# A change to a kernel

A Trainium2 kernel in raw Bass. Each change is traced through the code before it is run; then its result is given, and at the end why.

## The inputs

From the reference program:

~~~python
kernel_name = 'mk_xattn_seq_d4_seqx_r4_3cdad0'
~~~

The reference program's inputs, by name, type and shape:

~~~text
x: float32 [2, 1024, 256]
ctx_1024: float32 [2, 77, 256]
mask_BxS2_bf1: bool [2, 77]
mask_BxS_ik0: int32 [2, 1024]
L0_xattn_Wq: float32 [256, 256]
L0_xattn_Wk: float32 [256, 256]
L0_xattn_Wv: float32 [256, 256]
L0_xattn_Wo: float32 [256, 256]
L0_xattn_g_q: float32 [256]
L0_xattn_g_c: float32 [256]
L0_xattn_g_out: float32 [256]
L1_xattn_Wq: float32 [256, 256]
L1_xattn_bq: float32 [256]
L1_xattn_Wk: float32 [256, 256]
L1_xattn_bk: float32 [256]
L1_xattn_Wv: float32 [256, 256]
L1_xattn_bv: float32 [256]
L2_xattn_Wq: float32 [256, 256]
L2_xattn_bq: float32 [256]
L2_xattn_Wk: float32 [256, 256]
L2_xattn_bk: float32 [256]
L2_xattn_Wv: float32 [256, 256]
L2_xattn_bv: float32 [256]
L2_xattn_Wo: float32 [256, 256]
L2_xattn_bo: float32 [256]
L2_xattn_W1: float32 [256, 1024]
L2_xattn_b1: float32 [1024]
L2_xattn_W2: float32 [1024, 256]
L2_xattn_b2: float32 [256]
L3_xattn_ln1_g: float32 [256]
L3_xattn_ln1_b: float32 [256]
L3_xattn_ln2_g: float32 [256]
L3_xattn_ln2_b: float32 [256]
L3_xattn_ln3_g: float32 [256]
L3_xattn_ln3_b: float32 [256]
L3_xattn_a1_wq: float32 [256, 256]
L3_xattn_a1_wk: float32 [256, 256]
L3_xattn_a1_wv: float32 [256, 256]
L3_xattn_a1_wo: float32 [256, 256]
L3_xattn_a1_bo: float32 [256]
L3_xattn_a2_wq: float32 [256, 256]
L3_xattn_a2_wk: float32 [256, 256]
L3_xattn_a2_wv: float32 [256, 256]
L3_xattn_a2_wo: float32 [256, 256]
L3_xattn_a2_bo: float32 [256]
L3_xattn_ff_w1: float32 [256, 2048]
L3_xattn_ff_b1: float32 [2048]
L3_xattn_ff_w2: float32 [1024, 256]
L3_xattn_ff_b2: float32 [256]
L3_xattn_d_q1: float32 [1]
L3_xattn_d_k1: float32 [1]
L3_xattn_d_v1: float32 [1]
L3_xattn_d_w1: float32 [1]
L3_xattn_d_q2: float32 [1]
L3_xattn_d_k2: float32 [1]
L3_xattn_d_v2: float32 [1]
L3_xattn_d_w2: float32 [1]
~~~

## The kernel

This version passes the check below. Parts that the changes do not touch are left out, as marked.

~~~python
from contextlib import ExitStack
import concourse.bass as bass
from concourse import mybir
ALU = mybir.AluOpType
ACT = mybir.ActivationFunctionType
F32 = mybir.dt.float32
F16 = mybir.dt.float16
BF16 = mybir.dt.bfloat16
I32 = mybir.dt.int32
U8 = mybir.dt.uint8
AX = mybir.AxisListType.X
P = 128
B, S, D, H, M = 2, 1024, 256, 16, 77
# ... lines 14 to 18 left out
CT = 4
R = CT * P
NCH = T // CT
CB = NCH // B
# ... lines 23 to 34 left out
COLS = ["L0_xattn_g_q", "L0_xattn_g_c", "L1_xattn_bq", "L1_xattn_bk", "L2_xattn_bq", "L2_xattn_bk",
        "L3_xattn_ln1_g", "L3_xattn_ln1_b", "L3_xattn_ln2_g", "L3_xattn_ln2_b", "L3_xattn_ln3_g", "L3_xattn_ln3_b"]
COL_B1 = len(COLS)
COL_FB1 = COL_B1 + F2 // D
NCOL = COL_FB1 + F3 // D
ROWS = ["L0_xattn_g_out", "L1_xattn_bv", "L2_xattn_bv", "L2_xattn_bo", "L2_xattn_b2",
        "L3_xattn_a1_bo", "L3_xattn_a2_bo", "L3_xattn_ff_b2"]
DELTAS = ["L3_xattn_d_q1", "L3_xattn_d_k1", "L3_xattn_d_v1", "L3_xattn_d_w1",
# ... lines 43 to 47 left out
def program(nc, a, out, scratch):
    with ExitStack() as ctx:
        def sb(name, shape, dt=F32):
            return ctx.enter_context(nc.sbuf_tensor(name, shape, dt))
        def ps(name, shape, dt=F32):
            return ctx.enter_context(nc.psum_tensor(name, shape, dt))
        def sem(name):
            return ctx.enter_context(nc.semaphore(name))
        X = sb("X", [P, T, D])
# ... lines 57 to 59 left out
        W = {n: spare[:, i * DC * D:(i + 1) * DC * D].rearrange("p (k n) -> p k n", k=DC) for i, n in enumerate(WEIGHTS[0:8])}
# ... lines 61 to 67 left out
        rows = {n: sb("row_" + n, [P, D]) for n in ROWS}
        delta = sb("delta", [P, 8])
# ... lines 70 to 73 left out
        vecs = sb("vecs", [NCOL, D])
        cols = sb("cols", [P, DC, NCOL])
# ... lines 76 to 81 left out
        keep_i = sb("keep_i", [T, P], I32)
        keep_r = sb("keep_r", [T, P])
        kmask_u = sb("kmask_u", [P, B, M], U8)
        kmask = sb("kmask", [P, B, M])
# ... lines 86 to 113 left out
        AT1 = sb("AT1", [P, DC, R])
        QT = sb("QT", [P, DC, R])
        GL = QT
        vt = QT[0:M, 0, :]
        def stage(u):
            return (QT[:], AT1[:], QTr[:].rearrange("p (k j) c q -> p k (j c q)", k=2))[u // 2][:, u % 2, :]
        E = sb("E", [P, 2, H * M])
        ET_space = sb("ET", [P, NG, G * P])
        ET = ET_space[0:M]
        ET16 = ET.rearrange("p g n -> p (g n)").bitcast(BF16)[:, 0:NG * G * P].rearrange("p (g n) -> p g n", g=NG)
        mx = sb("mx", [P, 2, H])
        mx3 = sb("mx3", [P, 2, H])
        sm = sb("sm", [P, 2, H])
        rec = sb("rec", [P, 2, H])
        on = sb("on", [P, D])
        OT = sb("OT", [P, DC, P])
        junk = XT[:, 0, :].rearrange("p (i d) -> p i d", i=2)
        ss = sb("ss", [P, T])
        ssz = sb("ssz", [P, T])
        bst = sb("bst", [P, 2, 6])
        mvt = sb("mvt", [P, 2, 2])
        mv = [sb(f"mv{i}", [P, T, 2]) for i in range(3)]
        ms = [sb(f"ms{i}", [P, T]) for i in range(5)]
        rstd = [sb(f"rstd{i}", [P, T]) for i in range(5)]
        et_all = ET_space[:].rearrange("p g n -> p (g n)")
        QM = et_all[:, 0:S].bitcast(BF16).rearrange("p (h q) -> p h q", h=H)
        PT = et_all[:, S:2 * S].bitcast(BF16).rearrange("p (i n) -> p i n", i=2)
        EX = spare.rearrange("p (i n) -> p i n", i=SAB)
        E4 = [E[:, 0, :], E[:, 1, :], spare[:, 0:H * M], spare[:, H * M:2 * H * M]]
        e_all = E[:].rearrange("p i n -> p (i n)")
        RN = e_all[:, 0:SAB * S // 2].bitcast(F16).rearrange("p (i n) -> p i n", i=SAB)
        nmx = sb("nmx", [P, 2])
        nms = sb("nms", [P, 2])
        rsum = sb("rsum", [P, SAB])
        rrec = sb("rrec", [P, SAB])
        rfac = sb("rfac", [P, SAB])
        SP = ps("SP", [P, NG, 512])
        TP = ps("TP", [P, 2, 512])
        MP = ps("MP", [P, 2, 512])
        TP16 = [TP[:, i, :].bitcast(F16) for i in range(2)]
        KV_BANKS = [MP, TP]
        WT_BANKS = [TP[:, 0, :], MP[:, 0, :], MP[:, 1, :]]
        block = ctx.enter_context(nc.Block())
        names = {}
        def sm_(name):
            if name not in names:
                names[name] = sem(name)
            return names[name]
        xrow = a["x"].rearrange("b s d -> (b s) d").rearrange("(t p) d -> p t d", p=P)
        orow = out.rearrange("b s d -> (b s) d").rearrange("(t p) d -> p t d", p=P)
        srow = scratch.rearrange("b m q -> b (m q)").rearrange("b (t p d) -> b p t d", p=P, d=D)
        def col(name, k):
            c = COLS.index(name) if isinstance(name, str) else name
            return cols[:, k, c:c + 1]
        s_in = {n: sm_("in_" + n) for n in ("ctx", "small", "kmask", "kv0", "kv", "wq1", "w0", "x", "w2", "wbig", "w3", "mask")}
        class Cross:
            def __init__(self, i, wq, wo, qcol, kb):
                self.i, self.wq, self.wo, self.kb = i, wq, wo, kb
                self.quant = i == 3
            SHARED = ("xn", "xtp", "xt", "qp", "q", "sp", "mx", "sub", "sum", "pr", "rn", "exp", "vc", "trp", "et", "pv", "ot")
            def s(self, name):
                return sm_(f"att_{name}" if name in self.SHARED else f"l{self.i}_{name}")
            def k(self, t):
                return self.i * T + t
        AHEAD = 2
        def row(x, t):
            if isinstance(t, int):
                return x[:, t, :]
            return x[:, bass.ds(t, 1), :].rearrange("p o d -> p (o d)")
        def one(x, t):
            return x[:, t:t + 1] if isinstance(t, int) else x[:, bass.ds(t, 1)]
        def tiles(eng, emit):
            for t in range(CT):
                emit(t, t)
            with eng.Fori(1, NCH - 1) as n:
                for r in range(CT):
                    emit(n * CT + r, r)
            for t in range(T - CT, T):
                emit(t, t % CT)
        def within(t, off):
            return not isinstance(t, int) or 0 <= t + off < T
        def neighbour(chain, c, t, r, off):
            if isinstance(t, int):
                c, u = c + (t + off) // T, (t + off) % T
                return (chain[c], u, u % CT) if 0 <= c < len(chain) else None
            return chain[c], t + off, (r + off) % CT
        L0 = Cross(0, W["L0_xattn_Wq"], W["L0_xattn_Wo"], None, KB[0])
        L1 = Cross(1, WT["L1_xattn_Wq"], None, None, KB[1])
        L2 = Cross(2, W["L2_xattn_Wq"], W["L2_xattn_Wo"], None, KB[0])
        L3 = Cross(3, W["L3_xattn_a2_wq"], W["L3_xattn_a2_wo"], None, KB3)
        CHAIN = [L0, L1, L2]
        @block.sync
        def _(sp):
# ... lines 207 to 222 stand in the diff
            sp.dma_start(W2, a["L2_xattn_W2"].rearrange("(k p) n -> p k n", p=P)).then_inc(s_in["w2"], 16)
            for n in WEIGHTS[13:]:
                sp.dma_start(W[n][:], a[n].rearrange("(k p) n -> p k n", p=P)).then_inc(s_in["w3"], 16)
            for c in range(NCH):
                b, h = c // CB, c % CB
                sp.wait_ge(L1.s("ot"), L1.k(CT * (c + 1)))
                sp.dma_start(scratch[b].rearrange("(k p) q -> p k q", p=P)[:, :, h * R:(h + 1) * R], AT1[:]).then_inc(sm_("at_out"), 16)
                if h == CB - 1:
                    sp.wait_ge(sm_("at_out"), 16 * (c + 1))
                    sp.dma_start(A2[:, b * TB:(b + 1) * TB, :], srow[b]).then_inc(sm_("a2_in"), 16)
            sp.wait_ge(sm_("m_yp"), T)
            sp.dma_start(FW1, a["L3_xattn_ff_w1"].rearrange("(k p) n -> p k n", p=P)).then_inc(s_in["wbig"], 16)
            for c in range(NCH):
                sp.wait_ge(sm_("f_x"), CT * (c + 1))
                sp.dma_start(orow[:, c * CT:(c + 1) * CT, :], X[:, c * CT:(c + 1) * CT, :]).then_inc(sm_("stored"), 16)
            sp.wait_ge(sm_("stored"), 16 * NCH)
        @block.gpsimd
        def _(pool):
            g = nc.gpsimd
            g.memset(ident[:], 0.0).then_inc(sm_("id0"), 1)
            g.memset(ident16[:], 0.0).then_inc(sm_("id0"), 1)
            g.memset(head_of[:], 1.0).then_inc(sm_("id0"), 1)
            pool.wait_ge(sm_("id0"), 3)
            for m in (ident, ident16):
                g.affine_select(out=m[:], in_=m[:], compare_op=ALU.not_equal, fill=1.0, base=0,
                                pattern=[[-1, P]], channel_multiplier=1).then_inc(sm_("ident"), 1)
            g.affine_select(out=head_of[:], in_=head_of[:], compare_op=ALU.is_ge, fill=0.0, base=0,
                            pattern=[[-HD, HH]], channel_multiplier=1).then_inc(sm_("ho"), 1)
            pool.wait_ge(sm_("ho"), 1)
            g.affine_select(out=head_of[:], in_=head_of[:], compare_op=ALU.is_ge, fill=0.0, base=HD - 1,
                            pattern=[[HD, HH]], channel_multiplier=-1).then_inc(sm_("ho"), 1)
            g.memset(cst[:, 0:T], -0.5).then_inc(sm_("cst"), 1)
            g.memset(cst[:, T:T + 1], ROUND).then_inc(sm_("cst"), 1)
            g.memset(ones16[:], 1.0).then_inc(sm_("cst"), 1)
            g.memset(VC[:], 0.0).then_inc(sm_("cst"), 1)
            g.memset(VC16[:], 0.0).then_inc(sm_("cst"), 1)
            pool.wait_ge(sm_("cst"), 5)
            pool.wait_ge(sm_("css"), B)
            g.tensor_scalar(crs[:], css[:], 1.0 / D, 1e-6, ALU.mult, ALU.add).then_inc(sm_("crs"), 1)
            pool.wait_ge(sm_("crs"), 1)
            g.tensor_tensor(crs[:], crs[:], cst[0:M, 0:B], ALU.pow).then_inc(sm_("crs"), 1)
            def powers(ready, count, i, src, mean, eps, t0=0, t1=T):
                pool.wait_ge(ready, count)
                g.tensor_scalar(ms[i][:, t0:t1], src[:, t0:t1], mean, eps, ALU.mult, ALU.add)
                g.drain()
                g.tensor_tensor(rstd[i][:, t0:t1], ms[i][:, t0:t1], cst[:, t0:t1], ALU.pow).then_inc(sm_("rstd"), 1)
            def probabilities(L, t, r):
                e = E4[r].rearrange("p (h m) -> p h m", h=H)
                pool.wait_ge(L.s("pr"), L.k(t) + 1)
                if L.quant and within(t, -2):
                    pool.wait_ge(L.s("trp"), (L.k(t) - 1) * NG)
                mm = g.tensor_tensor(e, e, rec[:, r % 2, :].unsqueeze(2).broadcast_to((P, H, M)), ALU.mult)
# ... lines 275 to 319 left out
        def _(pe):
            pe.wait_ge(sm_("ident"), 2)
            pe.wait_ge(s_in["small"], 16 * (len(COLS) + 2))
            for k in range(DC):
                pe.transpose(SP[:, 3, k * NCOL:(k + 1) * NCOL], vecs[:, k * P:(k + 1) * P], ident[0:NCOL, 0:NCOL])
            pe.wait_ge(s_in["ctx"], 16)
# ... lines 326 to 355 left out
            def other_layers():
                pe.wait_ge(s_in["kv"], 16 * 6)
                pe.wait_ge(s_in["wq1"], 16)
                pe.wait_ge(sm_("kt"), 2)
                pe.wait_ge(sm_("vv"), 1)
                for i, n in enumerate(("L1_xattn_Wq", "L1_xattn_Wk", "L1_xattn_Wv")):
# ... lines 362 to 377 left out
            pe.wait_ge(s_in["kv0"], 32)
            keys_and_values(0)
            pe.wait_ge(s_in["w0"], 32)
# ... lines 381 to 385 left out
            def query_projection(L, t, half):
                if L is L2 and half == 0 and isinstance(t, int) and t == 0:
                    pe.wait_ge(s_in["w2"], 64)
# ... lines 389 to 397 left out
            def scores(L, t, r, half):
# ... lines 399 to 414 left out
                if half:
                    mm.then_inc(L.s("sp"), 1)
            def heads_of(g):
                return [g // 2 * HH + 2 * q + g % 2 for q in range(G)]
            def e_transposes(L, t, r, g):
# ... lines 420 to 422 left out
                for q, h in enumerate(heads_of(g)):
# ... lines 424 to 426 left out
            def values(L, t, r, g):
# ... lines 428 to 432 left out
                for q, h in enumerate(heads_of(g)):
# ... lines 434 to 500 left out
            def chunks(emit):
                emit(0)
                with pe.Fori(1, NCH - 1) as n:
                    emit(n)
                emit(NCH - 1)
            cross(CHAIN)
            def mlp_chunk(n):
# ... lines 508 to 516 left out
                if not (isinstance(n, int) and n == NCH - 1):
# ... lines 518 to 522 left out
            pe.wait_ge(s_in["w3"], 16 * len(WEIGHTS[13:]))
            pe.wait_ge(sm_("m_x"), T)
            def qkv_chunk(n):
# ... lines 526 to 541 left out
                if not (isinstance(n, int) and n == NCH - 1):
# ... lines 543 to 545 left out
            pe.wait_ge(sm_("a_rd"), 6 * NCH)
            pe.wait_ge(sm_("a_q"), 6 * NCH)
# ... lines 548 to 581 left out
                pe.wait_ge(sm_("sa_ot"), t + 1)
                for k in range(DC):
                    mm = pe.matmul(MP[:, 1, 0:D], OT[:, k, :], W["L3_xattn_a1_wo"][:, k, :], start=k == 0, stop=k == DC - 1)
                mm.then_inc(sm_("sa_yp"), 1)
            def sa_tile(b, t, before):
                for h in range(H):
                    sa_scores(b, t, h)
                    if before is not None:
                        if h == 6:
                            sa_out_transposes(t - 1)
                        if h == 9:
                            sa_out_projection(t - 1)
                    if h >= 3:
                        sa_transposes(t, h - 3)
                    elif before is not None:
                        sa_transposes(t - 1, h - 3 + H)
                    if h >= 4:
                        sa_values(b, t, h - 4)
                    elif before is not None:
                        sa_values(before, t - 1, h - 4 + H)
            for b in range(B):
                sa_tile(b, b * TB, b - 1 if b else None)
                with pe.Fori(b * TB + 1, (b + 1) * TB) as t:
                    sa_tile(b, t, b)
            for h in range(H, H + 4):
                if h < H + 3:
                    sa_transposes(T - 1, h - 3)
                sa_values(B - 1, T - 1, h - 4)
            sa_out_transposes(T - 1)
            sa_out_projection(T - 1)
            pe.wait_ge(sm_("sa_x"), T)
            cross([L3])
            pe.wait_ge(s_in["wbig"], 16)
            def ff_chunk(n):
                pe.wait_ge(sm_("f_xt"), DC * (n + 1))
                if isinstance(n, int) and n == 0:
                    pe.wait_ge(L3.s("z"), T)
                for f in range(F2 // P):
                    for half in (1, 0):
                        if not isinstance(n, int) or n or f >= 2:
                            pe.wait_ge(sm_("f_h" if half == 0 else "f_g"), n * (F2 // P) + f - 1)
                        for k in range(DC):
                            mm = pe.matmul(SP[:, 2 * (f % 2) + half, :], FW1[:, k, half * F2 + f * P:half * F2 + (f + 1) * P], XT[:, k, :],
                                           start=k == 0, stop=k == DC - 1)
                        mm.then_inc(sm_("f_hp"), 1)
                if not (isinstance(n, int) and n == NCH - 1):
                    chunk_transposes(sm_("f_xn"), n + 2, sm_("f_xtp"))
                pe.wait_ge(sm_("f_h"), (n + 1) * (F2 // P))
                mlp_out(n, W["L3_xattn_ff_w2"], sm_("f_x"), sm_("f_yp"))
            chunk_transposes(sm_("f_xn"), 1, sm_("f_xtp"))
            chunks(ff_chunk)
# ... lines 633 to 648 stand in the diff
            act.wait_ge(sm_("cT_p"), 1)
            s.activation(cols[:].rearrange("p k n -> p (k n)"), SP[:, 3, 0:DC * NCOL], ACT.Copy).then_inc(sm_("cols"), 1)
            s.activation(cT[:].rearrange("p k n -> p (k n)"), MP[:, 0, 0:DC * B * M], ACT.Copy).then_inc(sm_("cT"), 1)
            act.wait_ge(sm_("cols"), 1)
            act.wait_ge(sm_("cT_p"), 2)
            for k in range(DC):
                s.activation(cnT[:, k, :], MP[:, 1, k * B * M:(k + 1) * B * M], ACT.Copy, scale=col("L0_xattn_g_c", k)).then_inc(sm_("cT"), 1)
            act.wait_ge(sm_("cst"), 5)
            def evacuate_keys(i):
                act.wait_ge(sm_("kt_p"), i + 1)
                for h in range(DC):
                    src = KV_BANKS[i % 2][:, 0, h * B * M:(h + 1) * B * M]
                    if i == 0:
                        mm = s.activation(KT[i][:, h, :], src, ACT.Copy)
                    elif i == 3:
                        mm = s.activation(KT[i][:, h, :], src, ACT.Identity, scale=inv[:, 5:6], bias=cst[:, T:T + 1])
                    else:
                        mm = s.activation(KT[i][:, h, :], src, ACT.Relu if i == 1 else ACT.Identity, bias=col(f"L{i}_xattn_bk", h))
                    mm.then_inc(sm_("kt"), 1)
            def square_input(t):
                if t >= 2:
                    act.wait_ge(sm_("ss"), t - 1)
                s.activation(junk[:, t % 2, :], X[:, t, :], ACT.Square, accum_out=ss[:, t:t + 1]).then_inc(sm_("ss"), 1)
            def other_layers():
                for i, dst in enumerate((WT["L1_xattn_Wq"], W["L1_xattn_Wk"], W["L1_xattn_Wv"])):
                    act.wait_ge(sm_("wt_p"), i + 1)
                    s.activation(dst[:].rearrange("p k n -> p (k n)"), WT_BANKS[i], ACT.Copy).then_inc(sm_("wt"), 1)
                act.wait_ge(s_in["x"], 16 * NCH)
                for t in range(TB, T):
                    square_input(t)
                evacuate_keys(1)
                evacuate_keys(2)
                act.wait_ge(sm_("inv"), 1)
                evacuate_keys(3)
                act.wait_ge(sm_("keep_p"), 1)
                s.activation(keep[:], MP[:, 0, 0:T], ACT.Copy).then_inc(sm_("keep"), 1)
            evacuate_keys(0)
            def evacuate_xt(ready, ready_n, done, scale=None, bias=None):
                act.wait_ge(ready, ready_n)
                for k in range(DC):
                    if scale is None:
                        mm = s.activation(XT[:, k, :], TP[:, k, :], ACT.Copy)
                    elif bias is None:
                        mm = s.activation(XT[:, k, :], TP[:, k, :], ACT.Copy, scale=col(scale, k))
                    else:
                        mm = s.activation(XT[:, k, :], TP[:, k, :], ACT.Identity, scale=col(scale, k), bias=col(bias, k))
                    mm.then_inc(done, 1)
            def evacuate_input(L, t):
                act.wait_ge(L.s("xtp"), L.k(t) + 1)
                for k in range(DC):
                    src = TP[:, 1, k * P:(k + 1) * P]
                    if L.i == 0:
                        mm = s.activation(XTt[:, k, :], src, ACT.Copy, scale=col("L0_xattn_g_q", k))
                    elif L.i == 3:
                        mm = s.activation(XTt[:, k, :], src, ACT.Identity, scale=col("L3_xattn_ln2_g", k), bias=col("L3_xattn_ln2_b", k))
                    elif k == 0:
                        mm = s.activation(XTt[:].rearrange("p k n -> p (k n)"), TP[:, 1, 0:DC * P], ACT.Copy)
                mm.then_inc(L.s("xt"), 1)
            def evacuate_queries(L, t, r):
                act.wait_ge(L.s("qp"), L.k(t) + 1)
                for h in range(DC):
                    src, dst = SP[:, 3, h * P:(h + 1) * P], QTr[:, r, h, :]
                    if L.i == 0:
                        if h == 0:
                            mm = s.activation(QTr[:, r], SP[:, 3, 0:DC * P].rearrange("p (k n) -> p k n", k=DC), ACT.Copy)
                    elif L.i == 3:
                        if h == 0:
                            mm = s.activation(QTr[:, r], SP[:, 3, 0:DC * P].rearrange("p (k n) -> p k n", k=DC), ACT.Identity,
                                              scale=inv[:, 4:5], bias=cst[:, T:T + 1])
                    else:
                        mm = s.activation(dst, src, ACT.Relu if L.i == 1 else ACT.Identity, bias=col(f"L{L.i}_xattn_bq", h))
                mm.then_inc(L.s("qe" if L.quant else "q"), 1)
            def evacuate_output(L, t, r):
                act.wait_ge(L.s("pv"), L.k(t) + 1)
                src = MP[:, 0, 0:DC * P].rearrange("p (k n) -> p k n", k=DC)
                if L.i != 1:
                    s.activation(OT[:], src, ACT.Copy, scale=out_scale[:, 1:2] if L.quant else 1.0).then_inc(L.s("ot"), 1)
                    return
                if r == 0 and within(t, -CT):
                    act.wait_ge(sm_("at_out"), t * (16 // CT))
                s.activation(AT1[:, :, r * P:(r + 1) * P], src, ACT.Copy).then_inc(L.s("ot"), 1)
            def exponentials(L, t, r):
                act.wait_ge(L.s("sub"), L.k(t) + 1)
                scale = one(keep, t) if L.i == 1 else {0: SCALE, 2: SCALE, 3: sim_scale[:, 1:2]}[L.i]
                s.activation(E4[r], E4[r], ACT.Exp, scale=scale).then_inc(L.s("exp"), 1)
            def square(t, r):
                if within(t, -2):
                    act.wait_ge(sm_("ssz"), t - 1)
                act.wait_ge(L0.s("z"), t + 1)
                s.activation(junk[:, r % 2, :], row(X, t), ACT.Square, accum_out=one(ssz, t)).then_inc(sm_("ssz"), 1)
            def cross(chain):
                for t in range(AHEAD + 1):
                    evacuate_input(chain[0], t)
                    evacuate_queries(chain[0], t, t)
                for t in range(AHEAD - 1):
                    exponentials(chain[0], t, t)
                if chain is CHAIN:
                    other_layers()
                def tile(c, t, r):
                    L = chain[c]
                    ahead, fresh, before, done = (neighbour(chain, c, t, r, off) for off in (AHEAD - 1, AHEAD + 1, -1, -2))
                    if ahead:
                        exponentials(*ahead)
                    if before:
                        evacuate_output(*before)
                    if fresh:
                        evacuate_input(*fresh[:2])
                    for g in range(NG):
                        act.wait_ge(L.s("trp"), L.k(t) * NG + g + 1)
                        if L.quant:
                            s.activation(ET16[:, g, :], TP16[g % 2][0:M, 0:G * P], ACT.Copy, bias=-HROUND).then_inc(L.s("et"), 1)
                        else:
                            s.activation(ET[:, g, :], TP[0:M, g % 2, :], ACT.Copy).then_inc(L.s("et"), 1)
                        if g == 2 and fresh:
                            evacuate_queries(*fresh)
                    if done and done[0] is L0:
                        square(*done[1:])
# ... lines 766 to 772 stand in the diff
            act.wait_ge(sm_("ssz"), T)
            def act_chunks(emit):
                emit(0)
                with act.Fori(1, NCH - 1) as n:
                    emit(n)
                emit(NCH - 1)
            def mlp_chunk(n):
                for f in range(F2 // P):
                    act.wait_ge(sm_("m_hp"), n * (F2 // P) + f + 1)
                    s.activation(hT[:, f, :], SP[:, f % 4, :], ACT.Gelu_apprx_tanh, bias=col(COL_B1 + f // DC, f % DC)).then_inc(sm_("m_h"), 1)
                if not (isinstance(n, int) and n == NCH - 1):
                    evacuate_xt(sm_("m_xtp"), n + 2, sm_("m_xt"))
            evacuate_xt(sm_("m_xtp"), 1, sm_("m_xt"))
            act_chunks(mlp_chunk)
            def qkv_chunk(n):
                for u in range(3 * DC):
                    act.wait_ge(sm_("a_p"), n * 6 + u + 1)
                    if not isinstance(n, int) or n:
                        act.wait_ge(sm_("a_q"), n * 6 + u - 5)
                    bank = SP[:, u, :] if u < 4 else MP[:, u - 4, :]
                    s.activation(stage(u), bank, ACT.Identity, scale=inv[:, u // DC:u // DC + 1], bias=cst[:, T:T + 1]).then_inc(sm_("a_rd"), 1)
                if not (isinstance(n, int) and n == NCH - 1):
                    evacuate_xt(sm_("a_xtp"), n + 2, sm_("a_xt"), "L3_xattn_ln1_g", "L3_xattn_ln1_b")
            evacuate_xt(sm_("a_xtp"), 1, sm_("a_xt"), "L3_xattn_ln1_g", "L3_xattn_ln1_b")
            act_chunks(qkv_chunk)
            def sa_exponentials(t, h):
                k = t * H + h
                act.wait_ge(sm_("sa_nms"), k + 1)
                if not (isinstance(t, int) and k < SAB):
                    act.wait_ge(sm_("sa_rn"), k - SAB + 1)
                s.activation(EX[:, h % SAB, :], SP[:, 2 * (h % 2):2 * (h % 2) + 2, :].rearrange("p a n -> p (a n)"), ACT.Exp,
                             bias=nms[:, h % 2:h % 2 + 1], scale=sim_scale[:, 0:1],
                             accum_out=rsum[:, h % SAB:h % SAB + 1]).then_inc(sm_("sa_exp"), 1)
            def sa_evacuate_output(t):
                act.wait_ge(sm_("sa_otp"), t + 1)
                s.activation(OT[:].rearrange("p k n -> p (k n)"), MP[:, 1, 0:DC * P], ACT.Copy).then_inc(sm_("sa_ot"), 1)
            for h in range(H):
                sa_exponentials(0, h)
            with act.Fori(1, T) as t:
                for h in range(H):
                    if h == 8:
                        sa_evacuate_output(t - 1)
                    sa_exponentials(t, h)
            sa_evacuate_output(T - 1)
            cross([L3])
            def ff_chunk(n):
                for f in range(F2 // P):
                    act.wait_ge(sm_("f_hp"), (n * (F2 // P) + f) * 2 + 1)
                    if not isinstance(n, int) or n or f >= 2:
                        act.wait_ge(sm_("f_h"), n * (F2 // P) + f - 1)
                    s.activation(GL[:, f % 2, :], SP[:, 2 * (f % 2) + 1, :], ACT.Gelu, bias=col(COL_FB1 + 4 + f // DC, f % DC)).then_inc(sm_("f_g"), 1)
                if not (isinstance(n, int) and n == NCH - 1):
# ... lines 825 to 828 left out
        def _(dve):
# ... lines 830 to 841 left out
            dve.wait_ge(s_in["kmask"], 16)
            link(v.tensor_copy(kmask[:], kmask_u[:]))
            link(v.tensor_reduce(anykey[:], kmask[:], AX, ALU.max))
            link(v.tensor_scalar(kbias[:], kmask[0:1].unsqueeze(2).broadcast_to((1, B, GS, M)), -1.0, -NEG, ALU.add, ALU.mult))
            def block_diagonal(i, dst, part=None):
                dve.wait_ge(sm_("kt"), DC * (i + 1))
                for b in range(B):
                    for k in range(DC):
                        if part not in (None, b * DC + k):
                            continue
                        mm = v.tensor_tensor(dst[:, b, k], KT[i][:, k, b * M:(b + 1) * M].unsqueeze(1).broadcast_to((P, HH, M)),
                                             head_of[:].unsqueeze(2).broadcast_to((P, HH, M)), ALU.mult)
# ... lines 854 to 857 left out
            def context_values(i):
                dve.wait_ge(sm_("vv_p"), i + 1)
                src = KV_BANKS[i % 2][0:M, 1, :].rearrange("p (b d) -> p b d", b=B)
                if i < 3:
# ... lines 862 to 867 left out
                    for b in range(B):
                        mm = v.tensor_tensor(dst[:, b], src[:, b], rows[f"L{i}_xattn_bv"][0:M], ALU.add)
# ... lines 870 to 876 left out
            def other_layers():
                dve.wait_ge(s_in["mask"], 16 * (len(DELTAS) + 1 + len(ROWS)))
                link(v.reciprocal(inv[:], delta[:]))
# ... lines 880 to 882 left out
                link(v.tensor_tensor(tmp2[:], delta[:, 0:8:4], delta[:, 1:8:4], ALU.mult))
                link(v.tensor_scalar(sim_scale[:], tmp2[:], SCALE, None, ALU.mult))
                link(v.tensor_tensor(out_scale[:], delta[:, 2:8:4], delta[:, 3:8:4], ALU.mult))
                link(v.tensor_copy(keep_r[:], keep_i[:]))
# ... lines 887 to 899 left out
            def max_and_shift(L, t, r):
                dve.wait_ge(L.s("sp"), L.k(t) + 1)
# ... lines 902 to 907 left out
                for (src, dst), d in zip(split(E4[r]), ms_):
                    mm = v.tensor_tensor(dst, src, d.unsqueeze(d.ndim).broadcast_to(tuple(dst.shape)), ALU.subtract)
# ... lines 910 to 921 left out
            def residual(L, t):
                dve.wait_ge(L.s("yp"), t + 1)
                v.tensor_tensor(row(X, t), MP[:, 1, 0:D], row(X, t), ALU.add).then_inc(L.s("z"), 1)
            def head_sums(L, t, r):
                e = E4[r].rearrange("p (h m) -> p h m", h=H)
                dve.wait_ge(L.s("exp"), L.k(t) + 1)
                v.tensor_reduce(sm[:, r % 2, :], e, AX, ALU.add).then_inc(L.s("sum"), 1)
                dve.wait_ge(L.s("sum"), L.k(t) + 1)
                if not L.quant:
                    if L.i or within(t, -2):
                        dve.wait_ge(L.s("rn"), L.k(t) - 1)
                    v.reciprocal(rec[:, r % 2, :], sm[:, r % 2, :]).then_inc(L.s("pr"), 1)
                    return
                v.reciprocal(mx3[:, r % 2, :], sm[:, r % 2, :]).then_inc(L.s("rec3"), 1)
                dve.wait_ge(L.s("rec3"), t + 1)
                dve.wait_ge(L.s("rn"), L.k(t) - 1)
                v.tensor_scalar(rec[:, r % 2, :], mx3[:, r % 2, :], inv[:, 7:8], None, ALU.mult).then_inc(L.s("pr"), 1)
            def clip_probabilities(t, r):
                dve.wait_ge(L3.s("rn"), L3.k(t) + 1)
                v.tensor_scalar(E16[:, r % 2, :], E16[:, r % 2, :], HROUND + 255.0, None, ALU.min).then_inc(L3.s("clip"), 1)
            def query_input(L, t, r):
                x = row(X, t)
                if within(t, -CT):
                    dve.wait_ge(L.s("xtp"), L.k(t) - CT + 1)
                if L.i == 0:
                    v.tensor_scalar(xn[:, r, :], x, one(rstd[0], t), None, ALU.mult).then_inc(L.s("xn"), 1)
                elif L.i == 1:
                    v.scalar_tensor_tensor(out=xn[:, r, :], in0=x, scalar=one(rstd[1], t), in1=rows["L0_xattn_g_out"][:],
                                           op0=ALU.mult, op1=ALU.mult).then_inc(L.s("xn"), 1)
                    v.drain()
                    v.tensor_copy(x, xn[:, r, :]).then_inc(sm_("x1"), 1)
                elif L.i == 2:
                    v.tensor_tensor(xn[:, r, :], row(A2, t), x, ALU.add).then_inc(L.s("xn"), 1)
                    dve.wait_ge(L.s("xn"), L.k(t) + 1)
                    v.tensor_tensor(x, xn[:, r, :], rows["L2_xattn_bo"][:], ALU.add)
                else:
                    v.tensor_scalar(xn[:, r, :], x, one(mv[1][:, :, 0], t), one(rstd[3], t), ALU.subtract, ALU.mult).then_inc(L.s("xnn"), 1)
                    dve.wait_ge(L.s("xnn"), t + 1)
                    v.tensor_tensor(x, x, rows["L3_xattn_a2_bo"][:], ALU.add).then_inc(L.s("xn"), 1)
            def quantise_queries(t, r):
                dve.wait_ge(L3.s("qe"), t + 1)
                v.tensor_scalar(QTr[:, r], QTr[:, r], -ROUND, -128.0, ALU.add, ALU.max).then_inc(L3.s("qc"), 1)
                dve.wait_ge(L3.s("qc"), t + 1)
                v.tensor_scalar(QT2[:, r], QTr[:, r], 127.0, None, ALU.min).then_inc(L3.s("q"), 1)
            def statistics(t, r, i):
                v.drain()
                v.bn_stats(bst[:, r % 2, :], row(X, t))
                v.drain()
                v.bn_aggr(mvt[:, r % 2, :], bst[:, r % 2, :])
                v.drain()
                v.tensor_copy(row(mv[i], t), mvt[:, r % 2, :]).then_inc(sm_(f"mv{i}"), 1)
# ... lines 973 to 978 stand in the diff
                            dve.wait_ge(sm_("rstd"), 3)
                        if not isinstance(t, int) and r == 0:
                            dve.wait_ge(sm_("rstd"), 4)
                    if L is L2:
                        if isinstance(t, int) and t == 0:
                            dve.wait_ge(sm_("a2_in"), 16)
                            dve.wait_ge(sm_("x1"), T)
                        if not isinstance(t, int) and r == 0:
                            dve.wait_ge(sm_("a2_in"), 16 * B)
                    query_input(L, t, r)
                first = chain[0]
                for t in range(AHEAD + 2):
                    inputs(first, t, t % CT)
                if first.quant:
                    for t in range(AHEAD + 1):
                        quantise_queries(t, t)
                for t in range(AHEAD):
                    max_and_shift(first, t, t)
                if chain is CHAIN:
                    other_layers()
                chunk_values(first, 0)
                head_sums(first, 0, 0)
                def finish(L, t, r):
                    if L.wo is not None:
                        residual(L, t)
                    if L.quant:
                        statistics(t, r, 2)
                def tile(c, t, r):
                    L = chain[c]
                    done, after, ahead, fresh, new = (neighbour(chain, c, t, r, off) for off in (-2, 1, AHEAD, AHEAD + 1, AHEAD + 2))
                    if r == 0 and (c or within(t, -1)):
                        chunk_values(L, t)
                    if done:
                        finish(*done)
                    if new:
                        inputs(*new)
                    if L.quant:
                        clip_probabilities(t, r)
                    if ahead:
                        max_and_shift(*ahead)
                    if after:
                        head_sums(*after)
                    if L.quant and fresh:
                        quantise_queries(*fresh[1:])
                    if isinstance(t, int) and L is L0 and t < CT:
                        block_diagonal(1, KB[1], r)
                    if isinstance(t, int) and L is L0 and t >= CT:
                        block_diagonal(3, KB3, r)
                    if isinstance(t, int) and L is L1 and t < CT:
                        block_diagonal(2, KB[0], r)
                for c in range(len(chain)):
                    tiles(dve, lambda t, r, c=c: tile(c, t, r))
                finish(chain[-1], T - 2, CT - 2)
                finish(chain[-1], T - 1, CT - 1)
            def dve_chunks(emit):
                emit(0)
                with dve.Fori(1, NCH - 1) as n:
                    emit(n)
# ... lines 1037 to 1043 stand in the diff
                if not isinstance(n, int) or n:
                    dve.wait_ge(sm_("m_xtp"), n)
                v.tensor_copy(xn[:], chunk_of(X, n)).then_inc(sm_("m_xn"), 1)
                dve.wait_ge(sm_("m_xn"), n + 1)
                v.tensor_tensor(chunk_of(X, n), xn[:], rows["L2_xattn_b2"][:].unsqueeze(1).broadcast_to((P, CT, D)), ALU.add).then_inc(sm_("m_xb"), 1)
            def mlp_chunk(n):
                dve.wait_ge(sm_("m_xb"), n + 1)
                if not (isinstance(n, int) and n == NCH - 1):
                    mlp_input(n + 1)
                for j in range(CT):
                    t = n * CT + j
                    dve.wait_ge(sm_("m_yp"), t + 1)
                    v.tensor_tensor(row(X, t), MP[:, j % 2, 0:D], row(X, t), ALU.add).then_inc(sm_("m_x"), 1)
                    statistics(t, j, 0)
            dve.wait_ge(L2.s("z"), T)
            mlp_input(0)
            dve_chunks(mlp_chunk)
            def qkv_input(n):
                if not isinstance(n, int) or n:
                    dve.wait_ge(sm_("a_xtp"), n)
                for j in range(CT):
                    t = n * CT + j
                    mm = v.tensor_scalar(xn[:, j, :], row(X, t), one(mv[0][:, :, 0], t), one(rstd[2], t), ALU.subtract, ALU.mult)
                mm.then_inc(sm_("a_xn"), 1)
            def qkv_chunk(n):
                if not (isinstance(n, int) and n == NCH - 1):
                    qkv_input(n + 1)
                for u in range(3 * DC):
                    i, h = u // DC, u % DC
                    dve.wait_ge(sm_("a_rd"), n * 6 + u + 1)
                    st = stage(u)
                    if i < 2:
                        dst = (QT1, KT1)[i][:, h, n * R:(n + 1) * R] if isinstance(n, int) else (QT1, KT1)[i][:, h, bass.ds(n * R, R)]
                    else:
                        t = n * CT + 2 * h
                        dst = (V1[:, t:t + 2, :] if isinstance(t, int) else V1[:, bass.ds(t, 2), :]).rearrange("p t d -> p (t d)")
                    v.tensor_scalar(st, st, -ROUND, -128.0, ALU.add, ALU.max).then_inc(sm_("a_cl"), 1)
                    dve.wait_ge(sm_("a_cl"), n * 6 + u + 1)
                    v.tensor_scalar(dst, st, 127.0, None, ALU.min).then_inc(sm_("a_q"), 1)
            dve.wait_ge(sm_("m_x"), T)
            dve.wait_ge(sm_("mv0"), T)
            dve.wait_ge(sm_("rstd"), 5)
            qkv_input(0)
            dve_chunks(qkv_chunk)
            dve.wait_ge(sm_("a_q"), 6 * NCH)
            def sa_mask(t, half):
                v.tensor_tensor(QM[:, half * HH:(half + 1) * HH, :],
                                QT1[:, half, bass.ds(t * P, P)].unsqueeze(1).broadcast_to((P, HH, P)),
                                head_of16[:].unsqueeze(2).broadcast_to((P, HH, P)), ALU.mult).then_inc(sm_("sa_qm"), 1)
            def sa_max(t, h):
                dve.wait_ge(sm_("sa_sp"), t * H + h + 1)
                v.tensor_reduce(nmx[:, h % 2:h % 2 + 1], SP[:, 2 * (h % 2):2 * (h % 2) + 2, :].rearrange("p a n -> p (a n)"), AX,
# ... lines 1096 to 1110 left out
            def sa_bias(t):
                v.tensor_tensor(row(X, t), row(X, t), rows["L3_xattn_a1_bo"][:], ALU.add).then_inc(sm_("sa_b"), 1)
            def sa_residual(t):
                dve.wait_ge(sm_("sa_yp"), t + 1)
                dve.wait_ge(sm_("sa_b"), t + 1)
                v.tensor_tensor(row(X, t), MP[:, 1, 0:D], row(X, t), ALU.add).then_inc(sm_("sa_x"), 1)
# ... lines 1117 to 1158 left out
            def ff_input(n):
                if not isinstance(n, int) or n:
                    dve.wait_ge(sm_("f_xtp"), n)
                for j in range(CT):
                    t = n * CT + j
                    mm = v.tensor_scalar(xn[:, j, :], row(X, t), one(mv[2][:, :, 0], t), one(rstd[4], t), ALU.subtract, ALU.mult)
                mm.then_inc(sm_("f_xn"), 1)
                dve.wait_ge(sm_("f_xn"), n + 1)
                v.tensor_tensor(chunk_of(X, n), chunk_of(X, n), rows["L3_xattn_ff_b2"][:].unsqueeze(1).broadcast_to((P, CT, D)), ALU.add).then_inc(sm_("f_xb"), 1)
            def ff_chunk(n):
                for f in range(F2 // P):
                    dve.wait_ge(sm_("f_hp"), (n * (F2 // P) + f) * 2 + 2)
                    dve.wait_ge(sm_("f_g"), n * (F2 // P) + f + 1)
                    v.scalar_tensor_tensor(out=hT[:, f, :], in0=SP[:, 2 * (f % 2), :], scalar=col(COL_FB1 + f // DC, f % DC), in1=GL[:, f % 2, :],
                                           op0=ALU.add, op1=ALU.mult).then_inc(sm_("f_h"), 1)
                    if f == 1 and not (isinstance(n, int) and n == NCH - 1):
                        ff_input(n + 1)
                dve.wait_ge(sm_("f_xb"), n + 1)
                for j in range(CT):
                    t = n * CT + j
                    dve.wait_ge(sm_("f_yp"), t + 1)
                    v.tensor_tensor(row(X, t), MP[:, j % 2, 0:D], row(X, t), ALU.add).then_inc(sm_("f_x"), 1)
# ... lines 1181 to 1202 left out
~~~

## The check

Each version is built for the chip and then run in the instruction-level simulator with its race detector on. The run must end, and the outputs must be finite and agree with the reference within bounds. A version can fail by a data race, a semaphore race, a deadlock, NaN or inf, wrong values, a read of memory that it has not written, or a refusal by the build. The simulator fills memory that was never written with NaN and refuses most reads of bytes that still belong to an earlier tile. The race detector takes semaphore waits and drains, with what follows from them, as order. Queue order serves between TensorE's matmuls and transposes, except in the row-tile case below; on another engine it does not order a compute instruction's write after an earlier compute instruction's read, whatever the distance. It also counts as data races, when nothing orders them, two engines on one PSUM bank and 32-partition quadrant, reads included; two matmuls from different row tiles of one tiling mode into one bank and quadrant; and two Pool instructions in which different Q7 cores both read or both write the same 16 partitions, the cores being counted from each operand's start partition. A wait on an engine's compute instruction covers its earlier compute instructions. Most reads of SBUF or PSUM bytes last written under another tensor's name are refused, padding included.

## Change 1, to the kernel above

~~~diff
--- before.py
+++ after.py
@@ -207,16 +207,26 @@
             sp.dma_start(cx[:], a["ctx_1024"].rearrange("b m d -> m b d")).then_inc(s_in["ctx"], 16)
             def load(n, group):
                 sp.dma_start(W[n][:], a[n].rearrange("(k p) n -> p k n", p=P)).then_inc(s_in[group], 16)
+            for i, n in enumerate(COLS):
+                sp.dma_start(vecs[i:i + 1, :], a[n].rearrange("(o d) -> o d", o=1)).then_inc(s_in["small"], 16)
+            sp.dma_start(vecs[COL_B1:COL_FB1, :], a["L2_xattn_b1"].rearrange("(o d) -> o d", d=D)).then_inc(s_in["small"], 16)
+            sp.dma_start(vecs[COL_FB1:NCOL, :], a["L3_xattn_ff_b1"].rearrange("(o d) -> o d", d=D)).then_inc(s_in["small"], 16)
+            sp.dma_start(kmask_u[:], a["mask_BxS2_bf1"].rearrange("(o b) m -> o b m", o=1).broadcast_to((P, B, M))).then_inc(s_in["kmask"], 16)
             for n in WEIGHTS[0:2]:
                 load(n, "kv0")
             for c in range(NCH):
                 sp.dma_start(X[:, c * CT:(c + 1) * CT, :], xrow[:, c * CT:(c + 1) * CT, :]).then_inc(s_in["x"], 16)
-                if c == 0:
+                if c == CB - 1:
                     for n in ("L0_xattn_Wq", "L0_xattn_Wo"):
                         load(n, "w0")
             load("L1_xattn_Wq", "wq1")
             for n in WEIGHTS[2:8]:
                 load(n, "kv")
+            for i, n in enumerate(DELTAS):
+                sp.dma_start(delta[:, i:i + 1], a[n].rearrange("(o d) -> o d", o=1).broadcast_to((P, 1))).then_inc(s_in["mask"], 16)
+            sp.dma_start(keep_i[:], a["mask_BxS_ik0"].rearrange("b s -> (b s)").rearrange("(t p) -> t p", p=P)).then_inc(s_in["mask"], 16)
+            for n in ROWS:
+                sp.dma_start(rows[n][:], a[n].rearrange("(o d) -> o d", o=1).broadcast_to((P, D))).then_inc(s_in["mask"], 16)
             for n in ("L2_xattn_Wq", "L2_xattn_Wo"):
                 sp.dma_start(W[n][:], a[n].rearrange("(k p) n -> p k n", p=P)).then_inc(s_in["w2"], 16)
             sp.dma_start(W1, a["L2_xattn_W1"].rearrange("(k p) n -> p k n", p=P)).then_inc(s_in["w2"], 16)
@@ -633,16 +643,6 @@
         @block.scalar
         def _(act):
             s = nc.scalar
-            for i, n in enumerate(COLS):
-                act.dma_start(vecs[i:i + 1, :], a[n].rearrange("(o d) -> o d", o=1)).then_inc(s_in["small"], 16)
-            act.dma_start(vecs[COL_B1:COL_FB1, :], a["L2_xattn_b1"].rearrange("(o d) -> o d", d=D)).then_inc(s_in["small"], 16)
-            act.dma_start(vecs[COL_FB1:NCOL, :], a["L3_xattn_ff_b1"].rearrange("(o d) -> o d", d=D)).then_inc(s_in["small"], 16)
-            act.dma_start(kmask_u[:], a["mask_BxS2_bf1"].rearrange("(o b) m -> o b m", o=1).broadcast_to((P, B, M))).then_inc(s_in["kmask"], 16)
-            for i, n in enumerate(DELTAS):
-                act.dma_start(delta[:, i:i + 1], a[n].rearrange("(o d) -> o d", o=1).broadcast_to((P, 1))).then_inc(s_in["mask"], 16)
-            act.dma_start(keep_i[:], a["mask_BxS_ik0"].rearrange("b s -> (b s)").rearrange("(t p) -> t p", p=P)).then_inc(s_in["mask"], 16)
-            for n in ROWS:
-                act.dma_start(rows[n][:], a[n].rearrange("(o d) -> o d", o=1).broadcast_to((P, D))).then_inc(s_in["mask"], 16)
             act.wait_ge(s_in["ctx"], 16)
             for b in range(B):
                 s.activation(cn[:, b, :], cx[:, b, :], ACT.Square, accum_out=css[:, b:b + 1]).then_inc(sm_("css"), 1)
@@ -766,7 +766,7 @@
                 for c in range(len(chain)):
                     tiles(act, lambda t, r, c=c: tile(c, t, r))
                 evacuate_output(chain[-1], T - 1, CT - 1)
-            act.wait_ge(s_in["x"], 16 * NCH)
+            act.wait_ge(s_in["x"], 16 * CB)
             for t in range(TB):
                 square_input(t)
             cross(CHAIN)
@@ -973,6 +973,7 @@
             def cross(chain):
                 def inputs(L, t, r):
                     if L is L0 and not isinstance(t, int) and r == 0:
+                        dve.wait_ge(s_in["x"], 16 * NCH)
                         dve.wait_ge(sm_("rstd"), 2)
                     if L is L1:
                         if isinstance(t, int) and t == 0:
@@ -1037,7 +1038,7 @@
                 emit(NCH - 1)
             def chunk_of(x, n):
                 return x[:, n * CT:(n + 1) * CT, :] if isinstance(n, int) else x[:, bass.ds(n * CT, CT), :]
-            dve.wait_ge(s_in["x"], 16 * NCH)
+            dve.wait_ge(s_in["x"], 16 * CB)
             dve.wait_ge(sm_("rstd"), 1)
             cross(CHAIN)
             def mlp_input(n):
~~~

### Trace

1. The diff, hunk by hunk.
 - Sync block: the loads of `vecs` ("small", 14 DMAs), `kmask_u`, `delta`, `keep_i` and `rows` ("mask") arrive from the scalar queue. The "w0" pair moves from after x chunk `c == 0` to after `c == CB - 1`.
 - Scalar block: the same DMAs leave; `act.wait_ge(s_in["ctx"], 16)` stays.
 - Scalar, before `square_input(0..TB-1)`: the wait on `s_in["x"]` drops from `16 * NCH` to `16 * CB`.
 - Vector, `inputs`: a new wait `s_in["x"] >= 16 * NCH` for L0, symbolic t, r == 0.
 - Vector, before `cross(CHAIN)`: its wait drops from `16 * NCH` to `16 * CB`.

2. Constants. T is used for B*S = 2048 rows in tiles of P = 128, so T = 16. CT = 4, NCH = 16 // 4 = 4, CB = 4 // 2 = 2. Eight tiles per batch agrees with `(t p d)` over a scratch row and with `scratch[b]` receiving CB chunks. So `16 * NCH` = 64 and `16 * CB` = 32.

3. Moved small loads: are all increments still there? "small" gets len(COLS) + 2 = 14 DMAs, and PE waits `16 * (len(COLS) + 2)` = 224, the full total. "kmask" gets one and DVE waits 16. "mask" gets `len(DELTAS) + 1 + len(ROWS)` and DVE waits 16 times that, again the total. Destinations, shapes and broadcast sources are unchanged, and a plain copy is legal on SP as on ACT. These tensors have no writer before them. Nothing is lost.

4. Could the SP queue block one of them? In the printed part, the first SP wait is `sp.wait_ge(L1.s("ot"), ...)`, after all of these loads are issued. The moved DMAs themselves await nothing. The first ACT work that stays, Square on `cx`, awaits only "ctx", whose DMA is issued first on SP. No cycle arises.

5. Moved "w0" pair: after c = 1 rather than c = 0. PE waits `s_in["w0"], 32`, both DMAs. That closes whichever position they take.

6. Which X tiles are read behind the lowered waits? ACT: `square_input(t)` for t in range(TB), with TB = 8, reads X tiles 0 to 7, which are chunks 0 and 1. In `other_layers`, `act.wait_ge(s_in["x"], 16 * NCH)` stands before t = 8 to 15. The tile ranges match the intended split.

7. DVE: the prologue calls `inputs(first, t, ...)` for t = 0 to 3. Then `tile` at t = 0 to 3 has `new` = t + 4, i.e. 4 to 7, as integers. That is chunks 0 and 1 again. The first loop trip, n = 1, has t = 4 and new t = 8, r = (0 + 4) % 4 = 0, symbolic, so the new wait for 64 is met before tile 8. Middle trip n = 2: t = 8, new 12, same wait, already satisfied. After the loop, t = 12 to 15 belong to L0 only as `done` or current tiles; `new` is L1. `x` in L1 is therefore behind the 64 as well.

8. Could the new wait deadlock? All four x DMAs are unconditional and ahead of any printed SP wait, so 64 is reached. `rstd` 1 follows Squares of the first half on ACT by the waits shown, and the lowered count only lets them begin sooner. No hang follows.

9. Does 32 on `s_in["x"]` mean chunks 0 and 1? The writes are four DMAs in the loop `for c in range(NCH)`, each `.then_inc(s_in["x"], 16)`, all on one semaphore. Between the second and third stand only two `load(n, "w0")` DMAs; there is no `sp.wait_ge` between any of the four. So all four are in flight together, and none of their increments is ordered behind the ACT or DVE wait for 32.

10. Does one queue order them? The Trainium skill's DMA page states that completion is not FIFO per issuing engine and that two DMAs in flight sharing one semaphore let a later one's engine completions fill the count before an earlier one has landed. Each x chunk has 128 partitions outermost, so k = 16 and each engine posts +1 separately. One legal distribution: chunk 0 gives 16, chunk 1 gives 12, chunk 2 gives 4. The total is 32 with four engines' share of chunk 1 absent. ACT then squares tiles 4 to 7 with partitions not yet landed, and DVE reads the same tiles.

11. Does something else close it? The full wait of 64 formerly left a single way to meet the count: every increment. ACT now has no earlier wait on "x" before tile 7's Square, and DVE's `rstd` wait only leads back through ACT's Squares to the same ambiguous 32. "ctx" or "small" say nothing of x chunk 1. The later 64 waits come after the reads of tiles 0 to 7. The suspicion stands: the wait for 32 can be met by different increments, out of chunks 0 to 3.

12. Does the rest of the kernel ever use such a partial count safely? `at_out` is waited at 16 per chunk, but DMA c + 1 is issued only after `L1.s("ot")` reaches CT * (c + 2), which ACT gives after its own wait on `at_out` at the r == 0 tile that precedes the reuse of `AT1`. There the later increment is ordered behind the wait. The x loads have no such link, so the count is different in kind.

13. Weighing. Steps 3 to 5 and 8 find the moved loads, weights and new wait sound. The fault is in the two lowered waits: `s_in["x"] >= 32` on ACT and DVE with four unordered 16-increments able to meet it. That is a property of the program, present on every schedule, and belongs to semaphore ordering. The unordered read of X chunk 1 is its consequence and is second. Values may well come out right on a schedule where the chunks land in order. The forecast is a semaphore race on `in_x`.

Verdict before the run: it fails with a semaphore race (chance of passing: 10 in 100).

### Result

The version failed with a semaphore race.

~~~text
SemaphoreRace: Activation (I-6311) waits for semaphore $107 in_x >= 32, which can be met by SP (I-70) (incremented it to 16), SP (I-71) (incremented it to 32) and also by SP (I-74) (incremented it to 48), SP (I-75) (incremented it to 64): on hardware the wait may pass after either.
~~~

## Trying a fix

Step 9 found it: Activation's wait for `in_x >= 32` is the lowered one, I-70 and I-71 are chunks 0 and 1, I-74 and I-75 chunks 2 and 3. The late pair must be issued behind the early pair's full count; one SP wait serves both readers.

~~~diff
--- before.py
+++ after.py
@@ -220,4 +220,5 @@
                     for n in ("L0_xattn_Wq", "L0_xattn_Wo"):
                         load(n, "w0")
+                    sp.wait_ge(s_in["x"], 16 * CB)
             load("L1_xattn_Wq", "wq1")
             for n in WEIGHTS[2:8]:
~~~

When SP passes 32, only chunks 0 and 1 can have counted, and chunks 2 and 3 are issued afterwards. Their increments follow the counted ones, so both lowered waits are exact. The 64 waits still get every increment, and no semaphore is added. SP now waits early, but only on DMAs already issued, so no cycle arises. A second fault, hidden in left-out lines, is the main remaining risk. Chance of passing: 90 in 100.

The patched version passed the check.

The run confirms that the new SP wait closes the race. Both lowered waits stay at 32, and the simulator reports no race at either; the patched version was not run on a chip. The patch cures the fault but adds more order than needed: chunks 2 and 3, and every SP load behind them, no longer overlap chunks 0 and 1. "must be issued behind" is too strong: a semaphore of their own for chunks 2 and 3 would do, provided that each wait for 64 is rewritten to match.

## Why change 1 failed

An increment that a partial wait does not count is safe when it is ordered after that wait, or after the increments that the wait counted. The two late X loads were ordered after neither. Before the change the count of 64 was the whole total, which no subset can meet. The Trainium skill's DMA page warns that of two DMAs in flight on one semaphore the later can fill the earlier one's count, and reports stale partitions seen on trn2, so a chip could square or normalise X rows of chunk 0 or 1 that have not landed.

The trace in hindsight. The forecast was right. Step 9 decided it, and step 10's split of 16 + 12 + 4 holds. Two details are false. Step 12 has DMA c + 1 wait for `ot` to reach `CT * (c + 2)`; the code waits for `L1.k(CT * (c + 2))`, which is T = 16 higher, since `ot` is shared and L0 has already raised it. The ordering drawn from it still holds. Step 7 says that tiles 12 to 15 belong to L0 "only as `done` or current tiles"; at t = 12 the neighbours `after`, `ahead` and `fresh` are L0's tiles 13, 14 and 15. Its point about `new` stands.

Steps 2 and 6 inferred T and TB, whose definitions are left out. Steps 8 and 11 tied `rstd` to ACT's Squares although the calls of `powers` are left out; the finding stands without that. The first run stopped at ACT's wait, so DVE's twin was not reported. The patched version keeps both counts of 32, safe because the other two increments of `in_x` now follow the counted ones.

To carry over. When a wait counts only part of a semaphore's increments, check that every increment it does not count is ordered after that wait, or after the increments it counts; for DMAs, issue order on one queue does not make the first ones land first.
